# A change to a kernel

A Trainium2 kernel in raw Bass. Each change is traced through the code before it is run; then its result is given, and at the end why.

## The inputs

From the reference program:

~~~python
kernel_name = 'mk_prb_d1_jaxref_r4_a33c2a'
~~~

The reference program's inputs, by name, type and shape:

~~~text
L0_attn_x: float32 [4, 2048, 256]
L0_attn_wq1: float32 [128, 128]
L0_attn_bq1: float32 [128]
L0_attn_wk1: float32 [128, 128]
L0_attn_bk1: float32 [128]
L0_attn_wv1: float32 [128, 128]
L0_attn_bv1: float32 [128]
L0_attn_wo1: float32 [128, 128]
L0_attn_bo1: float32 [128]
L0_attn_wq2: float32 [128, 128]
L0_attn_bq2: float32 [128]
L0_attn_wk2: float32 [128, 128]
L0_attn_bk2: float32 [128]
L0_attn_wv2: float32 [128, 128]
L0_attn_bv2: float32 [128]
L0_attn_wo2: float32 [128, 128]
L0_attn_bo2: float32 [128]
L0_attn_g1: float32 [128]
L0_attn_be1: float32 [128]
L0_attn_g2: float32 [128]
L0_attn_be2: float32 [128]
L0_attn_w_ff1: float32 [1024, 256]
L0_attn_b_ff1: float32 [1024]
L0_attn_w_ff2: float32 [256, 1024]
L0_attn_b_ff2: float32 [256]
L0_attn_g_ff: float32 [256]
L0_attn_be_ff: float32 [256]
L0_ffn_W1: float32 [256, 1024]
L0_ffn_b1: float32 [1024]
L0_ffn_W2: float32 [1024, 256]
L0_ffn_b2: float32 [256]
~~~

## The kernel

This version passes the check below. Parts that the changes do not touch are left out, as marked.

~~~python
import numpy as np
import concourse.bass as bass
from concourse import mybir
from contextlib import ExitStack, contextmanager
B, S, D = 4, 2048, 256
DH = D // 2
HEADS, DK = 8, 16
FF = 1024
EPS = 1e-5
ALPHA, BETA = 0.1, 0.1
P = 128
TILES = S // P
CHUNK = 512
CHUNKS = S // CHUNK
CT = CHUNK // P
GROUPS = 2
GH = HEADS // GROUPS
ROW = P // GH
HB = FF // P
SLOT = 1024
SUM_LIMIT = 1e30
GROW = 64.0
K_PART = [0, 0, 1]
Q_PART = [0, 1, 0]
STACK = DK * len(K_PART)
ROWS = STACK + 2
PARTS = 2
PAIRS = HEADS // 2
HALF = P // 2
# ... lines 30 to 39 left out
ACT_USES = 12
SAMPLE = 16
MAX_TILES = SLOT // (HEADS * SAMPLE)
MAX_USES = {"sample": TILES * HEADS * SAMPLE // SLOT, "all": HEADS * TILES * 2}
# ... lines 44 to 49 stand in the diff
HT = 2
HALF_TOK = HT * P
HALVES = TILES // HT
# ... lines 53 to 59 stand in the diff
RSQRT_STEPS = 3 + 3 * NEWTON
class Semaphores:
    def __init__(self, new):
        self.x_in = [new(f"x_in_{cc}") for cc in range(CHUNKS)]
# ... lines 64 to 80 left out
        self.scores_made = new("scores_made")
        self.exp_done = new("exp_done")
        self.pv_done = new("pv_done")
        self.o_read = new("o_read")
# ... lines 85 to 96 left out
        self.ff_read = new("ff_read")
        self.back_in = new("back_in")
        self.o_ready = new("o_ready")
        self.stored = new("stored")
# ... lines 101 to 107 left out
    def settle(self, wait=None):
# ... lines 109 to 135 left out
def build(nc, x, packed, w_ff, w_ffn, out):
# ... lines 137 to 139 left out
    ctx = ExitStack()
    with ctx:
        def sb(name, shape, dt=f32):
            return ctx.enter_context(nc.sbuf_tensor(name, shape, dt))
# ... lines 144 to 146 left out
        fine = sb("fine", [P, B * UNITS2 + 8])
# ... lines 148 to 150 left out
        shared_end = nc.sbuf_base
# ... lines 152 to 160 left out
        holt_state = c("holt_state").rearrange("p (j i) -> p j i", i=2)
        carry = c("carry")[0:2, :]
        carry_state = c("carry_state")[0:2, :]
# ... lines 164 to 170 stand in the diff
        added = sem("added")
        checked = sem("checked")
        flagged = sem("flagged")
        held = sem("held")
        def hold(eng, semaphore, value):
            eng.wait_ge(semaphore, value)
            eng.sem_inc(held, 1)
        def batches(eng, prologue, middle, last):
            prologue(0)
            with eng.Fori(0, B - 1) as b:
                middle(b)
            last(B - 1)
        def batches_in_line(eng, prologue, middle, last):
            prologue(0)
            for b in range(B - 1):
                middle(b)
            last(B - 1)
# ... lines 188 to 191 left out
        def fast_programs():
# ... lines 193 to 195 left out
            v_sb = sb("v_sb", [P, 2, TILES, HEADS, DK + 1])
            p_sb = sb("p_sb", [P, 4, SLOT])
            k_st = sb("k_st", [P, PAIRS, S], f16)
            q_st = sb("q_st", [P, PAIRS, S], f16)
            wf_parts = sb("wf_parts", [P, 2, 4 * SLOT], f16)
            w_parts = sb("w_parts", [P, 2, 4 * SLOT], f16)
# ... lines 202 to 208 left out
            area = sb("area", [P, 4 * SLOT])
# ... lines 210 to 220 left out
            ffn_dram = dram("ffn_dram", (B, P, TILES, D), f32)
            xt_hi, xt_lo = xt_parts[:, 0], xt_parts[:, 1]
            hid_hi, hid_lo = hid_parts[:, 0], hid_parts[:, 1]
            w1_hi, w1_lo = (w_parts[:, i, 0:2 * FF].rearrange("p (k n) -> p k n", k=2) for i in range(2))
            w2_hi, w2_lo = (w_parts[:, i, 2 * FF:4 * FF].rearrange("p (m n) -> p m n", m=HB) for i in range(2))
            wf1_hi, wf1_lo = (wf_parts[:, i, 0:2 * FF].rearrange("p (k n) -> p k n", k=2) for i in range(2))
            wf2_hi, wf2_lo = (wf_parts[:, i, 2 * FF:4 * FF].rearrange("p (m n) -> p m n", m=HB) for i in range(2))
# ... lines 228 to 231 left out
            xt = area[:, 0:S], area[:, S:2 * S]
            yt_parts = area[:, 0:SLOT].bitcast(f16).rearrange("p (i n) -> p i n", i=2)
            yt_hi, yt_lo = yt_parts[:, 0], yt_parts[:, 1]
            h_one = area[:, 3 * SLOT:4 * SLOT].rearrange("p (i n) -> p i n", i=2)
            x4 = area[:, SLOT:2 * SLOT].rearrange("p (t n) -> p t n", t=CT)
            o4 = area[:, 2 * SLOT:3 * SLOT].rearrange("p (t n) -> p t n", t=CT)
            p_half = p_sb[:, :, :].rearrange("p i n -> p (i n)").bitcast(f16)
# ... lines 239 to 246 stand in the diff
            xn_used = sem("xn_used")
            work_made = sem("work_made")
            work_read = sem("work_read")
# ... lines 250 to 261 left out
            scores_made = sem("scores_made")
            exp_done = sem("exp_done")
            pv_done = sem("pv_done")
            o_read = sem("o_read")
# ... lines 266 to 292 left out
            ff_read = sem("ff_read")
            back_in = sem("back_in")
            o_ready = sem("o_ready")
            stored = sem("stored")
# ... lines 297 to 301 left out
            def fill(eng, a, g, stack, parts, which, landed):
                pairs = slice(GH // 2 * g, GH // 2 * (g + 1))
                for half in range(2):
                    for r, part in enumerate(parts):
# ... lines 306 to 308 left out
                        eng.dma_start(stack[at:at + DK, pairs, :], src).then_inc(landed[g], 16)
                    if which:
                        at = HALF * half + STACK
                        eng.dma_start(stack[at:at + 2, pairs, :], m_dram[a, :, GH * g + half:GH * (g + 1):2, :])\
                            .then_inc(landed[g], 16)
            def sync_program(sp):
# ... lines 315 to 317 left out
                def prologue(b):
                    for a in range(2):
                        br = 2 * b + a
                        for which, (parts, out_sem) in enumerate(((k_parts, k_out), (q_parts, q_out))):
                            hold(sp, parts_ready, 4 * br + 2 * which + 2)
                            sp.dma_start(part_dram[a, which].rearrange("i p s -> p i s"), parts).then_inc(out_sem, 16)
                        if a == 1:
                            hold(sp, k_out, 16 * br + 16)
                            for g in range(GROUPS):
                                fill(sp, 0, g, k_st, K_PART, 0, k_first_in)
# ... lines 328 to 347 left out
                def results(b):
                    hold(sp, second_out, 16 * (HALVES * (b + 1) + 2))
                    for cc in range(CHUNKS):
# ... lines 351 to 354 left out
                        sp.dma_start(one(out_v, b, cc), o4).then_inc(stored, 16)
                def middle(b):
                    attention(b, True)
                    prologue(b + 1)
# ... lines 359 to 365 stand in the diff
                load_x(0)
                sp.dma_start(con[:, :], packed).then_inc(consts_in, 16)
                sp.dma_start(w_raw, w_ffn).then_inc(raw_in, 16)
                sp.dma_start(wf_raw, w_ff).then_inc(wf_in, 16)
                sp.wait_ge(ones_made, 1)
                for pair in range(PAIRS):
                    for half in range(2):
                        at = HALF * half + STACK
                        sp.dma_start(k_st[at:at + 2, pair, :], k_ones).then_inc(ones_out, 16)
                batches_in_line(sp, prologue, middle, last)
                sp.wait_ge(second_out, 16 * (HALVES * B + 2))
                sp.wait_ge(stored, 16 * (CHUNKS * B + 1))
            def pool_program(pool):
# ... lines 379 to 382 left out
                def prologue(b):
                    spilled(2 * b)
                    for g in range(GROUPS):
                        fill(pool, 0, g, q_st, Q_PART, 1, stack_in)
                def residual(b):
                    hold(pool, work_read, b * order.uses + order.branch[0]["back"] + 2 + 4)
                    pool.wait_ge(ff_read, CHUNKS * b + 2)
                    pool.tensor_tensor(resid[:, :, :], xn[:, :, :], rows("bo", TILES), ALU.add).then_inc(xn_used, 1)
# ... lines 391 to 397 stand in the diff
                    n = CHUNKS * b + cc
                    y4 = resid[:, CT * cc:CT * (cc + 1), :]
                    pool.wait_ge(y_normal, n + 1)
# ... lines 401 to 427 left out
                pool.sem_inc(y_ready, 1)
                pool.sem_inc(hid_ready, 2)
                pool.memset(k_ones, GROW * GROW).then_inc(ones_made, 1)
                for a in range(2):
                    pool.memset(v_sb[:, a, :, :, DK:DK + 1], 1.0).then_inc(v_ones_made, 1)
# ... lines 433 to 437 left out
            def scalar_program(act):
                def prologue(b, before=None):
                    def copy(use, dst, form=lambda flat: flat):
                        act.wait_ge(work_made, b * order.uses + use + 1)
                        return act.activation(dst, form(slot[use % 4][:, :]), ACT.Identity)
                    for j in range(4):
                        k, tok = j // 2, slice((j % 2) * SLOT, (j % 2 + 1) * SLOT)
                        if k == 0:
                            copy(j, xt[0][:, tok])
                        act.wait_ge(work_made, b * order.uses + j + 1)
                        act.activation(xt_hi[:, k, tok], slot[j][:, :], ACT.Identity, scale=X_GROW).then_inc(act_saved, 1)
                    for a in range(2):
                        br = 2 * b + a
                        at = order.branch[a]
                        for which, (parts, first) in enumerate(((k_parts, at["k"]), (q_parts, at["q"]))):
                            if which == 1 and a == 0:
                                for i in range(2):
                                    copy(at["holt"] + i, xt[1][:, i * SLOT:(i + 1) * SLOT]).then_inc(act_saved, 1)
                            act.wait_ge(q_out if which else k_out, 16 * (br + 1))
                            for i in range(2):
                                act.wait_ge(work_made, b * order.uses + first + i + 1)
                                act.activation(parts[:, 0, i * SLOT:(i + 1) * SLOT], slot[(first + i) % 4][:, :], ACT.Identity,
                                               bias=bqk[:, 2 * a + which:2 * a + which + 1]).then_inc(first_part, 1)
                        for i in range(2):
                            copy(at["v"] + i, v_sb[:, a, 8 * i:8 * (i + 1), :, 0:DK],
                                 lambda flat: flat.rearrange("p (t h n) -> p t h n", t=8, n=DK)).then_inc(act_saved, 1)
                        if a == 1 and before is not None:
                            act.wait_ge(work_made, b * order.uses + at["y"] + 1)
                            act.activation(yt_hi, slot[at["y"] % 4][:, :], ACT.Identity, scale=Y_GROW).then_inc(yt_rounded, 1)
                        if a == 0:
                            for i in range(2):
                                copy(at["back"] + i, xn[:, 8 * i:8 * (i + 1), DH:D],
                                     lambda flat: flat.rearrange("p (t n) -> p t n", t=8)).then_inc(act_saved, 1)
                def first(b):
                    act.wait_ge(raw_in, 16)
                    act.activation(w_parts[:, 0], w_raw, ACT.Identity, scale=W_GROW).then_inc(w_split, 1)
                    prologue(b)
                    act.wait_ge(wf_in, 16)
                    act.wait_ge(w_split, 2)
                    act.activation(wf_parts[:, 0], wf_raw, ACT.Identity, scale=W_GROW).then_inc(wf_split, 1)
# ... lines 478 to 488 stand in the diff
                def nets(b, ahead=0):
                    for cc in range(CHUNKS):
                        n = CHUNKS * b + cc
# ... lines 492 to 500 left out
                def middle(b):
                    attention(b)
                    act.wait_ge(stored, 16 * (CHUNKS * b + 1))
# ... lines 504 to 506 left out
                    nets(b)
                def last(b):
                    attention(b)
# ... lines 510 to 516 stand in the diff
                act.wait_ge(consts_in, 16)
                batches_in_line(act, first, middle, last)
            def vector_program(dve):
                step = Steps(dve, dve_steps)
# ... lines 521 to 535 left out
                def normalise(tiles, arrived=None):
                    for i, tile in enumerate(tiles):
# ... lines 538 to 545 left out
                    for i, tile in enumerate(tiles):
# ... lines 547 to 551 left out
                    dve.tensor_copy(state[0:1, 0, :], xn[0:1, 0, 0:DH]).then_inc(state_saved, 1)
                def layer_norm(b, q):
                    dve.wait_ge(x_in[q], 16 * (b + 1))
                    normalise([xn[:, t, :] for t in range(CT * q, CT * (q + 1))])
# ... lines 556 to 562 stand in the diff
                    step(dve.stream_shuffle(den[:, :], o_sb[:, :], [DK] * 32))
                    step.settle()
                def invert(half):
                    cols = slice(half * HALF_TOK, (half + 1) * HALF_TOK)
                    step(dve.reciprocal(rden[:, cols], den[:, cols]))
                    step.settle()
                def attended(b, n):
                    a, g, c_ = UNIT_LIST[n]
# ... lines 571 to 574 left out
                def check_sums(b, n):
# ... lines 576 to 579 left out
                    step(dve.tensor_reduce(fine[:, ds(UNITS2 * b + n, 1)], den[:, :], AX.X, ALU.min))
                    step.settle()
                def add_projection(b, n):
                    a, g, c_ = UNIT_LIST[n]
                    u = UNITS2 * b + n
# ... lines 585 to 589 left out
                    part = resid[:, CT * c_:CT * (c_ + 1), a * DH:(a + 1) * DH]
# ... lines 591 to 610 left out
                def first_y(b, cc):
                    n = CHUNKS * b + cc
                    dve.wait_ge(out_read, UNITS2 * b + UNITS2 - CHUNKS + cc + 1)
                    normalise([resid[:, CT * cc + t, a * DH:(a + 1) * DH] for t in range(CT) for a in range(2)])
                    dve.sem_inc(y_normal, 1)
# ... lines 616 to 619 left out
                def finish(b, cc):
                    n = CHUNKS * b + cc
                    y4 = resid[:, CT * cc:CT * (cc + 1), :]
                    dve.wait_ge(stored, 16 * (n + 1))
                    dve.wait_ge(net_done, n + 2)
                    dve.wait_ge(y_ready, n + 2)
                    dve.scalar_tensor_tensor(o4, slot[2 + cc % 2][:, :].rearrange("p (t n) -> p t n", t=CT), 1.0 / (Y_GROW * W_GROW * W_GROW), y4,
                                             ALU.mult, ALU.add).then_inc(ff_read, 1)
                    dve.wait_ge(ff_read, n + 3)
# ... lines 629 to 636 left out
                def prologue(b, before=None):
# ... lines 638 to 640 left out
                    def pass_on(use):
                        dve.wait_ge(act_saved, ACT_USES * b + use + 1)
                        dve.sem_inc(work_read, 1)
                    def low_part(j):
                        k, tok = j // 2, slice((j % 2) * SLOT, (j % 2 + 1) * SLOT)
# ... lines 646 to 648 left out
                    def turn(a):
# ... lines 650 to 659 left out
                        dve.sem_inc(work_read, 1)
# ... lines 661 to 672 left out
                    for a in range(2):
# ... lines 674 to 678 left out
                        def split(which, parts, first, halves=range(2)):
                            for i in halves:
                                lo, hi = i * SLOT, (i + 1) * SLOT
                                dve.wait_ge(first_part, 4 * br + 2 * which + i + 1)
                                dve.scalar_tensor_tensor(parts[:, 1, lo:hi], slot[(first + i) % 4][:, :], bqk[:, 2 * a + which:2 * a + which + 1],
                                                         parts[:, 0, lo:hi], ALU.add, ALU.subtract).then_inc(parts_ready, 1)
                                dve.wait_ge(parts_ready, 4 * br + 2 * which + i + 1)
                                dve.sem_inc(work_read, 1)
# ... lines 687 to 695 left out
                        if at["holt"] is not None:
# ... lines 697 to 704 left out
                            dve.sem_inc(work_read, 1)
# ... lines 706 to 713 left out
                        else:
# ... lines 715 to 717 left out
                            dve.sem_inc(work_read, 1)
                        for i in range(MAX_USES["sample"]):
                            made(at["max"] + i)
                            dve.tensor_reduce(negmax[:, :, MAX_TILES * i:MAX_TILES * (i + 1)].rearrange("p h t -> p t h"),
                                              slot[(at["max"] + i) % 4][:, :].rearrange("p (t h k) -> p t h k", h=HEADS, k=SAMPLE),
                                              AX.X, ALU.max, negate=True).then_inc(work_read, 1)
# ... lines 724 to 730 stand in the diff
                        step(dve.tensor_tensor(part, tile, tile, ALU.mult))
                        step.settle()
                        step(dve.tensor_scalar(part, part, limit ** 2, None, ALU.is_le))
# ... lines 734 to 736 left out
                def attention(b, next_norm):
                    for n in range(UNITS2):
# ... lines 739 to 760 left out
                        else:
# ... lines 762 to 768 left out
                            if next_norm and n in NORM_UNITS:
                                layer_norm(b + 1, NORM_UNITS.index(n))
# ... lines 771 to 775 left out
                            if not next_norm and n in NORM_UNITS:
                                i_ = NORM_UNITS.index(n)
                                lo = i_ % 2 * 2 * FF
# ... lines 779 to 805 left out
                dve.sem_inc(work_read, 4)
                dve.sem_inc(o_read, 1)
                dve.sem_inc(ff_read, 2)
                dve.sem_inc(o_ready, 1)
# ... lines 810 to 813 left out
                dve.tensor_scalar(c("wqk"), c("wqk"), GROW, None, ALU.mult).then_inc(grown, 1)
                dve.tensor_scalar(c("bqk"), c("bqk"), GROW, None, ALU.mult).then_inc(grown, 1)
# ... lines 816 to 825 left out
                dve.wait_ge(second_out, 16 * (HALVES * B + 2))
                dve.wait_ge(stored, 16 * (CHUNKS * B + 1))
# ... lines 828 to 832 left out
            def tensor_program(pe):
                def narrow(out, lhs, rhs, start, stop):
                    for r in range(P // ROW):
                        mm = pe.matmul(out[ROW * r:ROW * (r + 1), :], lhs[:, ROW * r:ROW * (r + 1)], rhs, start=start, stop=stop,
                                       skip_group_check=True)
                    return mm
                def out_projection(b, n):
                    a, g, c_ = UNIT_LIST[n]
# ... lines 841 to 851 left out
                def second_hidden(b, i, k):
                    h = HALVES * b + i
                    if k == 4 and i > 0:
                        pe.wait_ge(out_read, UNITS2 * b + 2 * i)
# ... lines 856 to 860 left out
                    tok = slice(HALF_TOK * i, HALF_TOK * (i + 1))
# ... lines 862 to 865 left out
                def second_out_part(b, i, k):
# ... lines 867 to 870 left out
                    if k == 4:
                        pe.wait_ge(out_read, UNITS2 * b + 2 * i + 1)
# ... lines 873 to 885 left out
                def prologue(b, before=None):
# ... lines 887 to 894 left out
                    for j in range(4):
                        pe.wait_ge(normed, CHUNKS * b + 2 * (j % 2) + 2)
                        if j == 3 and before is not None:
                            out_projection(before, UNITS2 - 1)
                            pe.wait_ge(out_read, UNITS2 * b)
                        transpose8(j, lambda t: xn[:, 8 * (j % 2) + t, (j // 2) * DH:(j // 2 + 1) * DH])
                    for a in range(2):
# ... lines 902 to 914 left out
                        if at["holt"] is not None:
                            for k in range(CHUNKS):
# ... lines 917 to 923 left out
                                if k == 1:
                                    pe.sem_inc(work_made, 1)
# ... lines 926 to 938 left out
                        for i in range(2):
                            free(at["v"] + i)
                            for t in range(8):
                                tok = 8 * i + t
                                mm = pe.matmul(slot[(at["v"] + i) % 4][:, t * P:(t + 1) * P], xt[a][:, tok * P:(tok + 1) * P], wv[:, a, :],
# ... lines 944 to 950 left out
                        elif before is not None:
# ... lines 952 to 955 left out
                        for i in range(MAX_USES["sample"]):
                            free(at["max"] + i)
                            for t in range(MAX_TILES):
                                tok = slice((MAX_TILES * i + t) * P, (MAX_TILES * i + t + 1) * P)
                                cols = slice(t * HEADS * SAMPLE, (t + 1) * HEADS * SAMPLE)
                                mm = pe.matmul(slot[(at["max"] + i) % 4][:, cols], q_parts[:, 0, tok],
# ... lines 962 to 1007 stand in the diff
                    if cc >= 2:
                        pe.wait_ge(ff_read, n + 1)
                    for k in range(2):
# ... lines 1011 to 1014 left out
                def nets(b, following=None):
                    at = order.branch[1]
                    for cc in range(CHUNKS):
# ... lines 1018 to 1020 left out
                        for m in range(HB):
# ... lines 1022 to 1026 left out
                            for r, (w, src) in enumerate(((wf1_hi, yt_hi), (wf1_hi, yt_lo), (wf1_lo, yt_hi))):
# ... lines 1028 to 1031 left out
                        for t in range(CT):
# ... lines 1033 to 1036 left out
                            for m in range(HB):
                                if t == 0:
                                    pe.wait_ge(hid_ready, HB * n + m + 1 + 2)
                                for r, (src, w) in enumerate(((h_hi, wf2_hi), (h_hi, wf2_lo), (h_lo, wf2_hi))):
# ... lines 1041 to 1053 left out
                    nets(b, b + 1)
                def last(b):
                    attention(b)
                    out_projection(b, UNITS2 - 1)
# ... lines 1058 to 1064 stand in the diff
                pe.wait_ge(added, 2)
                pe.transpose(slot[0][0:1, 0:P], all_fine[:, :], ident).then_inc(checked, 1)
            return sync_program, pool_program, scalar_program, vector_program, tensor_program
        def general_programs():
# ... lines 1069 to 1078 left out
            v_sb = over("v_all", [P, 2, TILES, HEADS, ROW])
            p_sb = over("p_all", [P, 4, SLOT])
            stacks_at = at_byte[0]
            stacks = over("stacks_all", [P, 2, PAIRS, S])
            k_st = nc.alloc_sbuf_tensor_at("k_st_all", [P, PAIRS, S], f32r, offset=stacks_at)
            q_st = nc.alloc_sbuf_tensor_at("q_st_all", [P, PAIRS, S], f32r, offset=stacks_at + PAIRS * S * 4)
            scratch = over("scratch_all", [P, SLOT])
# ... lines 1086 to 1094 left out
            ones_dram = dram("ones_dram_all", (2, GH, S), f32)
            ffn_dram = dram("ffn_dram_all", (B, P, TILES, D), f32)
            def raw(ap):
                return ap.bitcast(f32)
            k_parts = p_sb[:, :, :].rearrange("p i n -> p (i n)").bitcast(f32r).rearrange("p (i s) -> p i s", i=PARTS)
            hidden = p_sb[:, :, :].rearrange("p i n -> p (i n)").rearrange("p (m n) -> p m n", m=HB)
            nets = stacks[:, 0].rearrange("p h s -> p (h s)")
            net_halves = nets[:, 0:4 * SLOT], nets[:, 4 * SLOT:8 * SLOT]
            w_ffn_sb, w_ff_sb = net_halves
            q_flat = q_st[:, :, :].rearrange("p h s -> p (h s)")
# ... lines 1105 to 1107 left out
            def chunk(i):
                return tail[:, i * SLOT:(i + 1) * SLOT].rearrange("p (t n) -> p t n", t=CT)
# ... lines 1110 to 1117 left out
            o_bank = [slot[3][:, i * CHUNK:(i + 1) * CHUNK] for i in range(2)]
# ... lines 1119 to 1129 left out
            def sync_program(sp):
# ... lines 1131 to 1143 left out
                def results(b, cc):
# ... lines 1145 to 1148 left out
                    sp.dma_start(one(out_v, b, cc), o4).then_inc(s.stored, 16)
# ... lines 1150 to 1167 left out
                sp.sem_inc(s.stored, 16)
                load_x(0)
                sp.wait_ge(ones_made, 1)
                sp.dma_start(ones_dram, q_st[0:2, 0:GH, :].bitcast(f32)).then_inc(ones_out, 16)
# ... lines 1172 to 1174 left out
                sp.wait_ge(s.second_out, 16 * CHUNKS * B)
                sp.wait_ge(s.stored, 16 * (CHUNKS * B + 1))
            def pool_program(pool):
# ... lines 1178 to 1184 left out
                def fill(a, g, stack, parts, which):
                    pairs = slice(GH // 2 * g, GH // 2 * (g + 1))
                    for half in range(2):
                        for r, part in enumerate(parts):
# ... lines 1189 to 1191 left out
                            pool.dma_start(raw(stack[at:at + DK, pairs, :]), src).then_inc(s.stack_in[g], 16)
# ... lines 1193 to 1233 left out
                pool.memset(q_st[0:2, 0:GH, :].bitcast(f32), GROW * GROW).then_inc(ones_made, 1)
                for a in range(2):
                    pool.memset(v_sb[:, a, :, :, DK:DK + 1], 1.0).then_inc(v_rest_made, 1)
                    pool.memset(v_sb[:, a, :, :, DK + 1:], 0.0).then_inc(v_rest_made, 1)
                pool.wait_ge(ones_out, 16)
                batches(pool, prologue, middle, last)
            def scalar_program(act):
# ... lines 1241 to 1274 left out
                def attention(b):
                    for n in range(2 * UNITS * STEPS):
                        act.wait_ge(s.scores_made, 2 * UNITS * STEPS * b + n + 1)
                        if n % 2 == 0:
                            act.wait_ge(s.pv_done, 2 * UNITS * TILES * b + n // 2 + 1)
                        act.activation(p_sb[:, n % 4, :], slot[n % 3][:, :], ACT.Exp, scale=0.25 / GROW ** 2).then_inc(s.exp_done, 1)
# ... lines 1281 to 1296 left out
                act.sem_inc(s.exp_done, 3)
                act.sem_inc(s.hid_read, 4)
                act.sem_inc(s.k_out, 16)
                act.sem_inc(s.q_out, 16)
                act.wait_ge(ones_out, 16)
                batches(act, first, middle, last)
            def vector_program(dve):
# ... lines 1304 to 1340 left out
                def prologue(b, before=None):
# ... lines 1342 to 1344 left out
                    def pass_on(use):
                        dve.wait_ge(s.act_saved, ACT_USES * b + use + 1)
                        dve.sem_inc(s.work_read, 1)
                    def turn(a):
# ... lines 1349 to 1358 left out
                        dve.sem_inc(s.work_read, 1)
# ... lines 1360 to 1363 left out
                    dve.wait_ge(s.o_read, 2 * UNITS * b + 2)
                    for a in range(2):
# ... lines 1366 to 1370 left out
                        def split(which, parts, first, halves=range(2)):
                            for i in halves:
                                lo, hi = i * SLOT, (i + 1) * SLOT
                                dve.wait_ge(s.first_part, 4 * br + 2 * which + i + 1)
                                dve.scalar_tensor_tensor(parts[:, 1, lo:hi], slot[(first + i) % 4][:, :], bqk[:, 2 * a + which:2 * a + which + 1],
                                                         raw(parts[:, 0, lo:hi]), ALU.add, ALU.subtract).then_inc(s.parts_ready, 1)
                                dve.wait_ge(s.parts_ready, 4 * br + 2 * which + i + 1)
                                dve.sem_inc(s.work_read, 1)
# ... lines 1379 to 1384 left out
                        if at["holt"] is not None:
# ... lines 1386 to 1388 left out
                            dve.sem_inc(s.work_read, 1)
# ... lines 1390 to 1397 left out
                        for h in range(HEADS):
# ... lines 1399 to 1402 left out
                            with dve.Fori(0, TILES // 2) as pair:
                                for i in range(4):
                                    j = at["max"] + 2 * TILES * h + i
                                    dve.wait_ge(s.work_made, w0 + j + 4 * pair + 1)
# ... lines 1407 to 1419 left out
                def attention(b, next_norm):
                    dve.wait_ge(s.second_out, 16 * CHUNKS * (b + 1))
                    den, rden = scratch[:, 0:CHUNK], scratch[:, CHUNK:]
                    for n, (a, g, c_) in enumerate(UNIT_LIST):
# ... lines 1424 to 1435 left out
                        dve.tensor_scalar(att_unit, att_unit, bv[:, GROUPS * a + g:GROUPS * a + g + 1], None, ALU.add)\
                            .then_inc(s.o_read, 1)
                        dve.wait_ge(s.o_read, u + 1 + 2)
# ... lines 1439 to 1457 left out
                def finish(b, cc, number, y4=y4, bank=slot[2]):
                    n = CHUNKS * b + cc
                    dve.wait_ge(s.stored, 16 * (n + 1))
                    dve.wait_ge(s.net_done, number + 2)
                    dve.tensor_tensor(o4, bank[:, :].rearrange("p (t n) -> p t n", t=CT), y4, ALU.add).then_inc(s.ff_read, 1)
                    dve.wait_ge(s.ff_read, n + 2)
# ... lines 1464 to 1503 left out
                dve.sem_inc(s.work_read, 4)
                dve.sem_inc(s.o_read, 2)
                for semaphore in (s.second_ready, s.y_ready, s.ff_read, s.o_ready, s.out_read):
                    dve.sem_inc(semaphore, 1)
# ... lines 1508 to 1512 left out
            def tensor_program(pe):
                def prologue(b, before=None):
# ... lines 1515 to 1535 left out
                    for a in range(2):
# ... lines 1537 to 1549 left out
                        if at["holt"] is not None:
                            for k in range(CHUNKS):
# ... lines 1552 to 1558 left out
                                if k == 1:
                                    pe.sem_inc(s.work_made, 1)
# ... lines 1561 to 1573 left out
                        for i in range(2):
                            free(at["v"] + i)
                            for t in range(8):
                                tok = 8 * i + t
# ... lines 1578 to 1585 left out
                        for h in range(HEADS):
                            hold(pe, s.all_ready, 2 * HEADS * br + 2 * h + 2)
                            for i in range(2 * TILES):
                                j = at["max"] + 2 * TILES * h + i
                                free(j)
                                for k in range(2):
                                    cols = slice((2 * (i % 2) + k) * CHUNK, (2 * (i % 2) + k + 1) * CHUNK)
# ... lines 1593 to 1623 left out
                def transpose_y(n, y, bank, read):
                    pe.wait_ge(s.y_ready, n + 2)
                    pe.wait_ge(s.ff_read, read)
# ... lines 1627 to 1635 left out
                def slots_free(b):
                    pe.wait_ge(s.hid_read, HB * CHUNKS * (2 * b + 1) + 4)
                    pe.wait_ge(s.ff_read, CHUNKS * b + 1)
                    pe.wait_ge(s.second_ready, CHUNKS * (b + 1) + 1)
                def out_projection(b, a, i):
                    if i == 0:
                        pe.wait_ge(s.o_read, UNITS * (2 * b + a + 1) + 2)
                    pe.wait_ge(s.out_read, CHUNKS * (2 * b + a) + i + (1 if a == 0 else 0))
                    bank = o_bank[1 if a == 0 else i % 2]
                    for t in range(CT):
                        tok = CT * i + t
# ... lines 1647 to 1650 left out
                def attention(b):
                    def scores(unit, kt):
                        a, g, c_ = UNIT_LIST[unit]
                        if kt == 0 and c_ == 0:
                            hold(pe, s.stack_in[g], 16 * LOADS_WIDE * (2 * b + a + 1))
                        for n in (2 * kt, 2 * kt + 1):
                            at = STEPS * unit + n
                            pe.wait_ge(s.exp_done, 2 * UNITS * STEPS * b + at - 2 + 3)
                            for k in range(2):
                                pair, rows_ = GH // 2 * g + n % 2, slice(HALF * k, HALF * k + ROWS)
                                mm = pe.matmul(slot[at % 3][:, k * CHUNK:(k + 1) * CHUNK], k_st[rows_, pair, kt * P:(kt + 1) * P],
                                               q_st[rows_, pair, c_ * CHUNK:(c_ + 1) * CHUNK], start=True, stop=True)
                            mm.then_inc(s.scores_made, 1)
                    scores(0, 0)
                    for unit, (a, g, c_) in enumerate(UNIT_LIST):
                        u = 2 * UNITS * b + unit
                        for kt in range(TILES):
# ... lines 1668 to 1671 left out
                            if kt == 0:
                                pe.wait_ge(s.o_read, u + 1)
                                if unit == UNITS + 1:
                                    pe.wait_ge(s.out_read, CHUNKS * (2 * b + 1) + 1)
                            pe.wait_ge(s.exp_done, STEPS * u + 2 * kt + 2 + 3)
# ... lines 1677 to 1681 left out
                            mm.then_inc(s.pv_done, 1)
# ... lines 1683 to 1700 left out
                def last(b):
# ... lines 1702 to 1707 left out
                    pe.wait_ge(s.out_read, 2 * CHUNKS * B + 1)
# ... lines 1709 to 1712 left out
                pe.sem_inc(s.pv_done, 2)
                pe.sem_inc(s.net_done, 1)
# ... lines 1715 to 1717 left out
        block = ctx.enter_context(nc.Block())
# ... lines 1719 to 1752 left out
def kernel(**inputs):
# ... lines 1754 to 1758 left out
    def put(name, a):
        lo, hi = COLS[name]
# ... lines 1761 to 1800 left out
~~~

## The check

Each version is built for the chip and then run in the instruction-level simulator with its race detector on. The run must end, and the outputs must be finite and agree with the reference within bounds. A version can fail by a data race, a semaphore race, a deadlock, NaN or inf, wrong values, a read of memory that it has not written, or a refusal by the build. The simulator fills memory that was never written with NaN and refuses most reads of bytes that still belong to an earlier tile. The race detector takes semaphore waits and drains, with what follows from them, as order. Queue order serves between TensorE's matmuls and transposes, except in the row-tile case below; on another engine it does not order a compute instruction's write after an earlier compute instruction's read, whatever the distance. It also counts as data races, when nothing orders them, two engines on one PSUM bank and 32-partition quadrant, reads included; two matmuls from different row tiles of one tiling mode into one bank and quadrant; and two Pool instructions in which different Q7 cores both read or both write the same 16 partitions, the cores being counted from each operand's start partition. A wait on an engine's compute instruction covers its earlier compute instructions. Most reads of SBUF or PSUM bytes last written under another tensor's name are refused, padding included.

## Change 1, to the kernel above

~~~diff
--- before.py
+++ after.py
@@ -44,6 +44,10 @@
 UNITS = GROUPS * CHUNKS
 UNITS2 = 2 * UNITS
 STEPS = 2 * TILES
+BLOCKS = [(3 * i, min(3 * i + 3, STEPS)) for i in range(-(-STEPS // 3))]
+LAST_BLOCK = len(BLOCKS) - 1
+EXPS = 2 * LAST_BLOCK + 1
+HALF_CHUNK = CHUNK // 2
 UNIT_LIST = [(a, g, c) for a in range(2) for g in range(GROUPS) for c in range(CHUNKS)]
 K_LOADS, Q_LOADS = 2 * len(K_PART), 2 * (len(Q_PART) + 1)
 LOADS_WIDE = 2 * (len(K_PART) * 2 + 2)
@@ -53,7 +57,7 @@
 X_GROW, Y_GROW, W_GROW = 8.0, 4.0, 64.0
 WF1_LIMIT, BF_LIMIT, GAMMA_LIMIT, BETA_LIMIT = 0.2 * W_GROW, 5.0, 2.5, 1.5
 B1_LIMIT, W1_LIMIT, W2_LIMIT = 10.0, 0.45 * W_GROW, 900.0 * W_GROW
-NET_KTS, FIRST_NET_KTS, PROJECTION_KT = [0, 2, 4, 6, 10, 12, 14, 15], [6, 8, 10, 11, 12, 13, 14, 15], 8
+NET_BLOCKS, FIRST_NET_BLOCKS, PROJECTION_BLOCK = [0, 1, 3, 4, 6, 8, 9, 10], [3, 4, 5, 6, 7, 8, 9, 10], 5
 NORM_UNITS, Y_UNITS = [5, 7, 9, 11], [13, 15]
 O_ROWS = list(range(DK + 1)) + [DK] * (ROW - DK - 1)
 NEWTON = 3
@@ -164,7 +168,8 @@
         def rows(name, k):
             lo, hi = COLS[name]
             return con[:, lo:hi].rearrange("p (k n) -> p k n", k=1).broadcast_to([P, k, hi - lo])
-        slot = [ctx.enter_context(nc.psum_tensor(f"slot{i}", [P, SLOT], f32)) for i in range(4)]
+        banks = ctx.enter_context(nc.psum_tensor("banks", [P, 4 * SLOT], f32))
+        slot = [banks[:, i * SLOT:(i + 1) * SLOT] for i in range(4)]
         def sem(name):
             return ctx.enter_context(nc.semaphore(name))
         consts_in = sem("consts_in")
@@ -239,8 +244,10 @@
             k_parts = p_half[:, 0:PARTS * S].rearrange("p (i s) -> p i s", i=PARTS)
             q_parts = p_half[:, PARTS * S:2 * PARTS * S].rearrange("p (i s) -> p i s", i=PARTS)
             h_hi, h_lo = (p_half[:, i * HB * CHUNK:(i + 1) * HB * CHUNK].rearrange("p (m n) -> p m n", m=HB) for i in range(2))
-            print("SBUF", nc.sbuf_base)
             o_bank, side = slot[3][:, 0:CHUNK], slot[3][:, CHUNK:]
+            p_flat = p_sb[:, :, :].rearrange("p i n -> p (i n)")
+            p_first = p_flat[:, 0:2 * SLOT], p_flat[:, 2 * SLOT:4 * SLOT]
+            p_third = area[:, 3 * SLOT:4 * SLOT], area[:, 0:SLOT]
             order = Order(MAX_USES["sample"], True)
             x_in = [sem(f"x_in_{cc}") for cc in range(CHUNKS)]
             xn_ready = sem("xn_ready")
@@ -359,7 +366,7 @@
                     results(b)
                 def last(b):
                     attention(b, False)
-                    hold(sp, pv_done, TILES * UNITS2 * (b + 1) + 2)
+                    hold(sp, pv_done, STEPS * UNITS2 * (b + 1))
                     results(b)
                 sp.sem_inc(stored, 16)
                 sp.sem_inc(second_out, 32)
@@ -391,7 +398,7 @@
                 def refill(b):
                     spilled(2 * b + 1)
                     for g in range(GROUPS):
-                        hold(pool, pv_done, TILES * (UNITS2 * b + CHUNKS * (g + 1)) + 2)
+                        hold(pool, pv_done, STEPS * (UNITS2 * b + CHUNKS * (g + 1)))
                         fill(pool, 1, g, k_st, K_PART, 0, stack_in)
                         fill(pool, 1, g, q_st, Q_PART, 1, stack_in)
                 def first_y(b, cc):
@@ -478,11 +485,18 @@
                     hold(act, k_out, 16 * 2 * (b + 1) + 16)
                     hold(act, q_out, 16 * 2 * (b + 1) + 16)
                 def attention(b):
-                    for n in range(UNITS2 * STEPS):
-                        act.wait_ge(scores_made, UNITS2 * STEPS * b + n + 1)
-                        if n % 2 == 0:
-                            act.wait_ge(pv_done, UNITS2 * TILES * b + n // 2 + 1)
-                        act.activation(p_sb[:, n % 4, :], slot[n % 3][:, :], ACT.Exp, scale=0.25 / GROW ** 2).then_inc(exp_done, 1)
+                    for unit in range(UNITS2):
+                        u = UNITS2 * b + unit
+                        for i, (lo, hi) in enumerate(BLOCKS):
+                            block = len(BLOCKS) * unit + i
+                            act.wait_ge(scores_made, EXPS * u + 2 * i + 1)
+                            if block >= 2:
+                                done = BLOCKS[i - 2][1] + (0 if i >= 2 else -STEPS)
+                                act.wait_ge(pv_done, STEPS * u + done)
+                            act.activation(p_first[block % 2], banks[:, 0:2 * SLOT], ACT.Exp, scale=0.25 / GROW ** 2).then_inc(exp_done, 1)
+                            if hi - lo == 3:
+                                act.wait_ge(scores_made, EXPS * u + 2 * i + 2)
+                                act.activation(p_third[block % 2], slot[2][:, :], ACT.Exp, scale=0.25 / GROW ** 2).then_inc(exp_done, 1)
                 def round_y(b, cc, ahead):
                     act.wait_ge(yt_made, (CHUNKS - 1) * b + cc + ahead)
                     act.activation(yt_hi, slot[2 + cc % 2][:, :], ACT.Identity, scale=Y_GROW).then_inc(yt_rounded, 1)
@@ -510,7 +524,6 @@
                     act.wait_ge(yt_made, (CHUNKS - 1) * b + 1)
                     act.activation(yt_hi, slot[2][:, :], ACT.Identity, scale=Y_GROW).then_inc(yt_rounded, 1)
                     nets(b, 1)
-                act.sem_inc(exp_done, 3)
                 act.sem_inc(hid_read, 4)
                 act.sem_inc(k_out, 16)
                 act.sem_inc(q_out, 16)
@@ -556,7 +569,7 @@
                     dve.sem_inc(normed, 1)
                 def evict(b, n):
                     u = UNITS2 * b + n
-                    hold(dve, pv_done, TILES * (u + 1) + 2)
+                    hold(dve, pv_done, STEPS * (u + 1))
                     dve.stream_shuffle(o_sb[:, :], o_bank, O_ROWS).then_inc(o_read, 1)
                     hold(dve, o_read, u + 2)
                 def denominators():
@@ -724,7 +737,8 @@
                         if a == 1:
                             turn(1)
                 def weights_fine(tests):
-                    flat = area[:, 0:2 * FF]
+                    dve.wait_ge(stored, 16 * (CHUNKS * (B - 1) + 1))
+                    flat = area[:, SLOT:SLOT + 2 * FF]
                     for i, tile, limit in tests:
                         col = B * UNITS2 + i
                         part = flat[:, 0:tile.shape[-1]]
@@ -962,46 +976,64 @@
                                                k_diag[:, :, :].rearrange("p h k -> p (h k)"), start=True, stop=True)
                             mm.then_inc(work_made, 1)
                 def attention(b):
-                    def scores(unit, kt):
+                    def scores(unit, i):
                         a, g, c_ = UNIT_LIST[unit]
-                        if kt == 0 and c_ == 0:
+                        u = UNITS2 * b + unit
+                        if i == 0 and c_ == 0:
                             hold(pe, stack_in[g], 16 * ((K_LOADS + 2 * Q_LOADS) * b + (Q_LOADS, K_LOADS + 2 * Q_LOADS)[a]))
                             if a == 0:
                                 hold(pe, k_first_in[g], 16 * K_LOADS * (b + 1))
-                        for n in (2 * kt, 2 * kt + 1):
-                            at = STEPS * unit + n
-                            pe.wait_ge(exp_done, UNITS2 * STEPS * b + at - 2 + 3)
-                            if at == 2:
-                                pe.wait_ge(ff_read, CHUNKS * b + 1)
-                            for k in range(2):
-                                pair, rows_ = GH // 2 * g + n % 2, slice(HALF * k, HALF * k + ROWS)
-                                mm = pe.matmul(slot[at % 3][:, k * CHUNK:(k + 1) * CHUNK], k_st[rows_, pair, kt * P:(kt + 1) * P],
-                                               q_st[rows_, pair, c_ * CHUNK:(c_ + 1) * CHUNK], start=True, stop=True)
-                            mm.then_inc(scores_made, 1)
-                    scores(0, 0)
-                    for unit, (a, g, c_) in enumerate(UNIT_LIST):
+                        lo, hi = BLOCKS[i]
+                        for n in range(lo, hi):
+                            if n == lo and (u > 0 or i > 0):
+                                pe.wait_ge(exp_done, EXPS * u + 2 * i - (1 if i else 0))
+                            if n == lo + 2:
+                                if u > 0 or i > 0:
+                                    pe.wait_ge(exp_done, EXPS * u + 2 * i - (0 if i else 1))
+                                if unit == 0 and i == 0:
+                                    pe.wait_ge(ff_read, CHUNKS * b + 1)
+                            kt, tok = n // 2, c_ * CHUNK + n % 2 * HALF_CHUNK
+                            for j in range(GH):
+                                pair, rows_ = GH // 2 * g + j // 2, slice(HALF * (j % 2), HALF * (j % 2) + ROWS)
+                                at = SLOT * (n - lo) + CHUNK * (j % 2) + HALF_CHUNK * (j // 2)
+                                mm = pe.matmul(banks[:, at:at + HALF_CHUNK], k_st[rows_, pair, kt * P:(kt + 1) * P],
+                                               q_st[rows_, pair, tok:tok + HALF_CHUNK], start=True, stop=True)
+                            if n >= lo + 1:
+                                mm.then_inc(scores_made, 1)
+                    def values(unit, i):
+                        a, g, c_ = UNIT_LIST[unit]
                         u = UNITS2 * b + unit
-                        net_kts = FIRST_NET_KTS if unit == 0 else NET_KTS
-                        for kt in range(TILES):
-                            if kt + 1 < TILES:
-                                scores(unit, kt + 1)
-                            elif unit + 1 < UNITS2:
-                                scores(unit + 1, 0)
-                            if kt in net_kts:
-                                (second_out_part if unit % 2 else second_hidden)(b, unit // 2, net_kts.index(kt))
-                            if kt == PROJECTION_KT and unit > 0:
+                        lo, hi = BLOCKS[i]
+                        block = len(BLOCKS) * unit + i
+                        if i == 0:
+                            pe.wait_ge(o_read, u + 1)
+                            if unit == 0:
+                                pe.wait_ge(ff_read, CHUNKS * b + 2)
+                        for n in range(lo, hi):
+                            if n == lo:
+                                pe.wait_ge(exp_done, EXPS * u + 2 * i + 1)
+                            if n == lo + 2:
+                                pe.wait_ge(exp_done, EXPS * u + 2 * i + 2)
+                            kt, cols = n // 2, slice(n % 2 * HALF_CHUNK, (n % 2 + 1) * HALF_CHUNK)
+                            p = (p_first if n < lo + 2 else p_third)[block % 2]
+                            for j in range(GH):
+                                at = SLOT * ((n - lo) % 2) + CHUNK * (j % 2) + HALF_CHUNK * (j // 2)
+                                mm = pe.matmul(o_bank[ROW * j:ROW * j + DK + 1, cols], v_sb[:, a, kt, GH * g + j, :], p[:, at:at + HALF_CHUNK],
+                                               start=(n == 0), stop=(n >= STEPS - 2), skip_group_check=True)
+                            mm.then_inc(pv_done, 1)
+                    for unit in range(UNITS2):
+                        net_blocks = FIRST_NET_BLOCKS if unit == 0 else NET_BLOCKS
+                        for i in range(len(BLOCKS)):
+                            scores(unit, i)
+                            if i > 0:
+                                values(unit, i - 1)
+                            elif unit > 0:
+                                values(unit - 1, LAST_BLOCK)
+                            if i in net_blocks:
+                                (second_out_part if unit % 2 else second_hidden)(b, unit // 2, net_blocks.index(i))
+                            if i == PROJECTION_BLOCK and unit > 0:
                                 out_projection(b, unit - 1)
-                            if kt == 0:
-                                pe.wait_ge(o_read, u + 1)
-                                if unit == 0:
-                                    pe.wait_ge(ff_read, CHUNKS * b + 2)
-                            pe.wait_ge(exp_done, STEPS * u + 2 * kt + 2 + 3)
-                            for j in range(GH):
-                                n = 2 * kt + j // 2
-                                mm = pe.matmul(o_bank[ROW * j:ROW * j + DK + 1, :], v_sb[:, a, kt, GH * g + j, :],
-                                               p_sb[:, n % 4, (j % 2) * CHUNK:(j % 2 + 1) * CHUNK],
-                                               start=(kt == 0), stop=(kt == TILES - 1), skip_group_check=True)
-                            mm.then_inc(pv_done, 1)
+                    values(UNITS2 - 1, LAST_BLOCK)
                 def transpose_y(b, cc, bank):
                     n = CHUNKS * b + cc
                     pe.wait_ge(y_ready, n + 2)
@@ -1058,7 +1090,6 @@
                     pe.wait_ge(out_read, UNITS2 * (b + 1))
                     transpose_y(b, 0, slot[2]).then_inc(yt_made, 1)
                     nets(b)
-                pe.sem_inc(pv_done, 2)
                 pe.sem_inc(net_done, 1)
                 pe.wait_ge(consts_in, 16)
                 batches_in_line(pe, first, middle, last)
~~~

### Trace

1. Hunks in order.
   - Constants: `BLOCKS`, `LAST_BLOCK`, `EXPS`, `HALF_CHUNK`.
   - Net positions are re-indexed from key tiles to blocks.
   - PSUM: four `slot` tensors become slices of one `banks` [128, 4096] f32.
   - SBUF aliases: `p_first` is the two halves of `p_sb`; `p_third` is `area[3072:4096]` and `area[0:1024]`. A print goes.
   - sync, pool and `evict`: `pv_done` thresholds count `STEPS`, and the +2 goes.
   - ACT attention: one exp over slots 0 and 1, and one over slot 2, per block. The preset `exp_done` 3 goes.
   - `weights_fine`: adds a wait on `stored` and moves its scratch to `area[1024:3072]`.
   - PE attention: rewritten as `scores` and `values`. The preset `pv_done` 2 goes.

2. Constants. TILES=16 and STEPS=32, so there are 11 blocks: (0,3), (3,6), ..., (27,30), (30,32). LAST_BLOCK=10 and EXPS=21, which is ten blocks of two exps and one of one. `banks` takes 16 KiB per partition, exactly PSUM. Slot i covers banks 2i and 2i+1, as four 4 KiB tensors would.

3. Score layout. With n-lo in 0..2, `at = SLOT*(n-lo)+CHUNK*(j%2)+HALF_CHUNK*(j//2)` puts j=0 and 2 in the first bank of the slot and j=1 and 3 in the second, 256 columns each. Could two row tiles meet in one bank? Rows start at `HALF*(j%2)`, so bank parity equals row tile; they stay apart. j=2 starts with `start=True` in j=0's bank and clears its bits, but each output is one finished matmul, and only bits are cleared, not data.

4. Heads. `fill` places head GH*g+2*pair+half; the code uses pair j//2 and half j%2, which is head GH*g+j, and `values` takes `v_sb[..., GH*g+j, :]`. Query columns: `tok` adds 256 for odd n, and the output `cols` use the same n%2. These agree.

5. `scores_made`. It is incremented at n=lo+1 and lo+2: two per full block, one for (30,32), 21 per unit. ACT waits for 21u+2i+1 and 21u+2i+2. Block 0: 1 and 2; block 5: 11 and 12; block 10: 21. The first increment rides on n=lo+1's last matmul, and matmuls complete in order, so slots 0 and 1 are both full.

6. `exp_done` seen by PE. Before slots 0 and 1 are rewritten in block i>0, the value is 21u+2i-1, the first exp of block i-1. For i=0 it is 21u, block 10 of the previous unit. Before slot 2: 21u+2i for i>0, the third exp of i-1; for i=0, 21u-1, which is block 9's third exp (21(u-1)+20), since block 10 has none. `values` waits for 21u+2i+1 and +2, the exps that made its operands. No preset is needed, because u=0, i=0 skips the wait.

7. Reuse of P. ACT waits when `block >= 2`. For i=5: BLOCKS[3][1]=12, so pv_done >= 32u+12, covering n=0..11. For i=0: BLOCKS[-2][1]-32 = -2, so 32u-2, previous n through 29, which is block 9. For i=1: BLOCKS[-1][1]-32 = 0, so 32u. The parity `11*unit+i` alternates across units, so block-2 is the right predecessor. At a batch start blocks 0 and 1 have no pv wait; scores_made comes after all earlier PE reads, and a wait covers earlier instructions of that engine.

8. Deadlock? PE issues scores(i-1), values(i-2), scores(i), values(i-1). The exp of block i needs scores(i) and values(i-2), both already issued; scores(i) needs exp(i-1), which needs values(i-3). No cycle closes. The other consumers use multiples of 32: `evict` 32(u+1), `refill` 32(16b+4(g+1)), sync 512(b+1), all reached by PE's 32 increments per unit.

9. Accumulation in `o_bank`. n=0 has `start=True` on columns 0:256; n=1 writes 256:512 with start False. Does n=1 add to the last unit's sums? The Trainium skill's PSUM page says a first matmul clears the bits of the whole 2 KiB bank on the quadrants it writes. Head j fills rows 32j.., its own quadrant, so n=1 finds clear bits and overwrites. n=2 and n=3 then add. The four heads do not clear one another's quadrants. `values` at i=0 waits `o_read` u+1 (preset 1), so the previous eviction is over before the clear.

10. Index into P: `SLOT*((n-lo)%2)` gives 0, 1024, 0; the third comes from `p_third`, 1024 wide. Block (30,32) never touches `p_third`. Types are f32 throughout, as for `v_sb`. The exp reads 2048 PSUM columns across banks 0-3; the Trainium skill's advanced-details page allows several PSUM banks in one instruction. PE meanwhile writes slot 2 or slot 3, other banks.

11. `p_third` against other users of `area`. `area[3072:4096]` is also xt[1]'s upper half and `h_one`; `area[0:1024]` is xt[0]'s lower half and `yt_parts`. PE's order is prologue(b+1), nets(b), attention(b+1). Its xt and yt reads precede the scores, and it has waited `hid_ready` for every m, after which `h_one` should be spent; the producer lines are left out. ACT writes only after `scores_made`. After attention, new xt writes wait `work_made` and ACT's yt writes wait `work_made` or `yt_made`, both from PE instructions behind the last `values`. So PE's reads of P are ordered before them.

12. `weights_fine`, printed as used around `not next_norm`; its call sites are left out. The range `area[1024:3072]` is x4 and o4, 2048 wide, and misses both `p_third` pieces. The new wait is 16*13: the preset plus the 12 stores of batches 0..2, all issued by sync before `last`. So o4 is no longer being stored. In the last batch sync reloads x4 only after pv_done 32*64; unit 15's values waited for eviction 14 on DVE, behind the checks at units 5..11. A call before the batch loop would hang, but no printed line shows one.

13. Net order. NET_BLOCKS has eight entries, 0,1,3,4 then 6,8,9,10, with the projection at 5, keeping four, projection, four. At k==4 the wait `out_read` 16b+2i needs projection 2i-1, issued at block 5. Unit 0's nets start at block 3, after values(0,0) waited `ff_read` 4b+2, so bank 7 is free. All nets of a unit still precede its final values, so DVE sees the former order.

14. First scores of a batch. Slots 0 and 1 have no wait on prologue reads beyond the stack holds, and slot 2 has `ff_read` 4b+1. For b=0 that is met by the preset 2. Whether the `free` uses cover the last sample reductions of a=1 lies in left-out lines; the set of slots first written, 0, 1, 2, and the holds before them are not weakened by the change. At the batch's end, values(15, 10) waits 21u+21, so every exp has read its slot before the next transposes.

15. Weighing. The counters, parities and bank assignments all agree. The riskiest new access is ACT's write into `p_third` inside `area`, closed by `act.wait_ge(scores_made, EXPS * u + 2 * i + 2)` together with the pv_done wait; the bank-wide clear at n=0 is second. The remaining doubt is in hidden users of `area` and hidden calls of `weights_fine`. The forecast is a pass.

Verdict before the run: it passes the check (chance of passing: 82 in 100).

### Result

The version passed the check. It also gave the right result on a Trainium2 chip.

## Why change 1 passed

A near version failed with a data race:

~~~text
PsumBankConflict: PSUM bank conflict (core 0): Activation READ(banks) and the earlier PE WRITE(banks) both use PSUM bank 0, partitions 0-31, and nothing orders them: the earlier instruction is PE instruction #180 and engine Activation is only synchronized with PE instructions through #173.
Prior Instruction I-21020 :  PE Matmult out=[dt.float32@banks_set+256:[[4096, 128], [1, 256]]] in=[dt.float16@q_st_set+2304:[[8192, 50], [1, 256]], dt.float16@k_st_set+2176:[[8192, 50], [1, 128]]] start_tensor_calc=True stop_tensor_calc=True tile_size=(64, 128) tile_position=(0, 0) 
[cut]
~~~

From that version to this one:

~~~diff
--- before.py
+++ after.py
@@ -986,5 +986,5 @@
                         lo, hi = BLOCKS[i]
                         for n in range(lo, hi):
-                            if n == lo and u > 0:
+                            if n == lo and (u > 0 or i > 0):
                                 pe.wait_ge(exp_done, EXPS * u + 2 * i - (1 if i else 0))
                             if n == lo + 2:
~~~

The most fragile place is the reuse of slots 0 and 1 between blocks of the first unit. PE writes `banks[:, 0:2 * SLOT]` again for block 1 while ACT's exp may still be reading block 0, and only an `exp_done` wait separates them. The line `if n == lo and (u > 0 or i > 0):` emits it; for u=0, i=1 it waits for 1, the exp of block 0. Only u=0, i=0 skips it, where no exp has run.

The near version has `if n == lo and u > 0:`, so with u=0 no block waits before slots 0 and 1.

Its message names a PE write at banks+256 with q_st+2304 and k_st+2176. That decodes to pair 1, tok 256, kt 1: n=3, j=2, the first step of block 1.

ACT was ordered only through PE #173. Counting four matmuls per n back from #180 makes #173 the last matmul of n=1, which carries the first `scores_made`. The reading instruction is therefore likely block 0's exp over slots 0 and 1.

The rule, that two engines may not use one bank and quadrant unordered, stands in the check's text, in the message and in the Trainium skill's PSUM page.

The trace in hindsight. Step 6 decided it. Its value for i>0, 21u+2i-1, gives 1 at u=0, i=1, and it notes that u=0, i=0 skips the wait; the near version drops that wait for every i at u=0.

Step 15 ranked the `p_third` write as the riskiest access; the near run shows one that sits in the PSUM reuse of step 6.

Steps 11, 12 and 14 rested partly on left-out lines: PE's prologue order and the last uses of `area`, the calls of `weights_fine`, and the `free` waits. The passing run settles these doubts for the checker, and the chip result agrees for the output.

To carry over. When a PSUM ring is regrouped into larger blocks and its preset credits are dropped, evaluate each guard around a reuse wait at the first unit's second block, where the buffer is already in use though the unit index is still zero.
